# Attention, spectral state-space and mixture-of-experts layers in one fused kernel

A Trainium2 kernel in raw Bass, and a series of changes to it. Each change is traced through the code, then its result is given.

The kernel runs attention, a spectral state-space part and mixture-of-experts layers, with `x` held in SBUF. In `moe` rows are scattered to an expert-ordered DRAM buffer, and `over_slot_tiles` then walks 39 slot tiles, eight steps unrolled, a loop from 8 to 36 by four, and the rest unrolled. The sync engine loads a tile into `xg`, the tensor engine transposes and multiplies it twice through `psX`, `psH` and `psY`, the scalar engine makes `xgT` and applies Silu into `hT`, the vector engine copies `w1`, `target`, `targeti` and `y`, and gpsimd scatters `y` by `targeti`. `xg`, `y`, `target` and `targeti` have four places and the other stages two. Each engine runs its own stream of steps, and between engines only counting semaphores such as `s_x`, `s_h`, `s_m2`, `s_y` and `s_st` order one stage after another.

## The inputs

The reference program's inputs, by name, type and shape:

~~~text
L0_attn_a_x: float32 [4, 512, 128]
L0_attn_a_Wq: float32 [128, 128]
L0_attn_a_bq: float32 [128]
L0_attn_a_Wk: float32 [128, 128]
L0_attn_a_bk: float32 [128]
L0_attn_a_Wv: float32 [128, 128]
L0_attn_a_bv: float32 [128]
L0_attn_a_Wo: float32 [128, 128]
L0_attn_a_bo: float32 [128]
L0_attn_b_norm_g: float32 [128]
L0_attn_b_norm_b: float32 [128]
L0_attn_b_Wconcept: float32 [128, 128]
L0_attn_b_bconcept: float32 [128]
L0_attn_b_Wcg: float32 [128, 128]
L0_attn_b_bcg: float32 [128]
L0_attn_b_Wfg: float32 [64, 128]
L0_attn_b_bfg: float32 [64]
L0_attn_b_Wtg: float32 [1, 128]
L0_attn_b_btg: float32 [1]
L0_attn_b_Wband: float32 [4, 128]
L0_attn_b_bband: float32 [4]
L0_attn_b_Wsp: float32 [128, 128]
L0_attn_b_freq_importance: float32 [64]
L0_attn_b_log_decay: float32 [64]
L0_attn_b_frequencies: float32 [64]
L0_attn_b_dt: float32 [64]
L0_attn_b_Wgate: float32 [128, 128]
L0_attn_b_bgate: float32 [128]
L0_attn_b_Wfs: float32 [128, 128]
L0_attn_b_output_scale: float32 [1]
L0_attn_b_norm2_g: float32 [128]
L0_attn_b_norm2_b: float32 [128]
L0_attn_b_W1: float32 [512, 128]
L0_attn_b_b1: float32 [512]
L0_attn_b_W2: float32 [128, 512]
L0_attn_b_b2: float32 [128]
L0_ffn_W1: float32 [8, 512, 128]
L0_ffn_W2: float32 [8, 128, 512]
L0_ffn_Wr: float32 [8, 128]
~~~

## The kernel

This version passes the check below. Parts that the changes do not touch are left out, as marked.

~~~python
from contextlib import ExitStack
import concourse.bass as bass
import numpy as np
from concourse import mybir
ALU = mybir.AluOpType
ACT = mybir.ActivationFunctionType
AX = mybir.AxisListType
F32 = mybir.dt.float32
BF16 = mybir.dt.bfloat16
I32 = mybir.dt.int32
U32 = mybir.dt.uint32
P = 128
B, S, D = 4, 512, 128
NT = B * S // P
TPB = S // P
EPS = 1e-5
ROUND = 12582912.0
NE, DFF = 8, 512
FT = DFF // P
NSLOT = (2 * NT * P + NE * (P - 1)) // P
GT = TPB
NG = NT // GT
REGION = B * S + P
ROW = D + 1
# ... lines 25 to 33 left out
    def link(self, instruction):
        self.did(instruction)
        self.settle()
def phase_semaphores(nc, ctx, tag):
# ... lines 38 to 41 left out
    def sem(name):
        made.append(nc.alloc_semaphore(f"{tag}_{name}"))
        return made[-1]
    ctx.callback(clear)
    return sem
def bc(ap, n, at):
    shape = list(ap.shape)
    return ap.unsqueeze(at).to_broadcast(shape[:at] + [n] + shape[at:])
def active(tile):
    return not isinstance(tile, int) or 0 <= tile < NSLOT
def later(tile, n):
    return not isinstance(tile, int) or tile >= n
def over_slot_tiles(engine, step, steps=NSLOT + 3):
    for i in range(8):
        step(i, i % 4)
    with engine.Fori(8, 36, 4) as i:
        for u in range(4):
            step(i + u, u)
    for i in range(36, steps):
        step(i, i % 4)
def moe(nc, tag, ps, x, c, mw, pads, xs_dram, ys_dram, s_weights):
    w1t, w2t, wrt = mw["w1"], mw["w2"], mw["wr"]
    with ExitStack() as ctx:
        def sb(name, shape, dt=F32):
            return ctx.enter_context(nc.sbuf_tensor(f"{tag}_{name}", shape, dt))
# ... lines 67 to 84 left out
        sloti = sb("sloti", [P, NT, 2], U32)
        tiles = sb("tiles", [1, NE])
        tiles_upto = sb("tiles_upto", [1, NE])
        pad_start = sb("pad_start", [1, NE], I32)
        passed = sb("passed", [1, NSLOT, NE])
        passed_tiles = sb("passed_tiles", [1, NSLOT, NE])
        eid = sb("eid", [1, NSLOT])
        first_tile = sb("first_tile", [1, NSLOT])
        eoff = sb("eoff", [1, NSLOT], I32)
        roff = sb("roff", [1, NSLOT], I32)
        gap = sb("gap", [P, NT])
        egap = sb("egap", [P, NT])
        gate = sb("gate", [P, 2, NT])
        xg = sb("xg", [P, 4, ROW])
        xgT = sb("xgT", [P, 2, P])
        w1 = sb("w1", [P, 2, DFF])
        hT = sb("hT", [P, 2, DFF])
        y = sb("y", [P, 4, D])
        target = sb("target", [P, 4])
        targeti = sb("targeti", [P, 4], U32)
        ytok = sb("ytok", [P, 2, NT, D])
        s_chain = sem("dve_chain")
        s_mv = sem("moments")
        s_std = sem("std")
        s_number = sem("row_numbers")
        s_xn = sem("xn")
        s_copy = sem("second_rows")
        s_t = sem("xnT_psum")
        s_tc = sem("xnT_copied")
        s_lg = sem("logits")
        s_ch = sem("chosen")
        s_rank = sem("ranks")
        s_total = sem("totals")
        s_gap = sem("gap")
        s_egap = sem("exp_gap")
        s_slot = sem("slots")
        s_off = sem("expert_offsets")
        s_pad = sem("pad_rows_written")
        s_scat = sem("scattered")
        s_xg = [sem(f"xg_loaded{i}") for i in range(4)]
        s_tgt = sem("targets_copied")
        s_x = sem("xgT_psum")
        s_xc = sem("xgT_copied")
        s_m1 = sem("hidden_psum")
        s_h = sem("hidden")
        s_w1 = sem("w1_of_tile")
        s_m2 = sem("y_psum")
        s_y = sem("y_copied")
        s_st = [sem(f"y_scattered{i}") for i in range(4)]
        s_go = sem("scatter_may_start")
        s_res = [[sem(f"results_loaded{k}_{g}") for g in range(NG)] for k in range(2)]
        s_out = sem("combined")
        psX = lambda i: ps[:, i % 2, 0:P]
        psH = lambda i: ps[:, 2 + i % 2, :]
        psY = lambda i: ps[:, 6 + i % 2, 0:D]
        flat = lambda a: a.rearrange("p a b -> p (a b)")
        block = ctx.enter_context(nc.Block())
        @block.vector
        def _(dve):
            ch = Chain(dve, s_chain)
            def moments(g):
                for t in range(g * GT, (g + 1) * GT):
                    ch.did(dve.bn_stats(stats[:, t, :], x[:, t, :]))
                ch.settle()
                for t in range(g * GT, (g + 1) * GT):
                    dve.bn_aggr(mv[:, t, :], stats[:, t, :]).then_inc(s_mv, 1)
            def normalize(g):
                dve.wait_ge(s_std, g + 1)
                ch.link(dve.reciprocal(rstd[:, g * GT:(g + 1) * GT], std[:, g * GT:(g + 1) * GT]))
                for t in range(g * GT, (g + 1) * GT):
# ... lines 155 to 206 left out
                                      bc(c["slot_tile"][0:1, :], NE, 2), ALU.is_le))
            ch.did(dve.tensor_reduce(eid[:, :], passed[:, :, :], AX.X, ALU.add))
            ch.link(dve.tensor_tensor(passed_tiles[:, :, :], passed[:, :, :], bc(tiles[:, :], NSLOT, 1), ALU.mult))
            dve.tensor_scalar(eoff[:, :], eid[:, :], float(NE - 1), float(DFF), ALU.min, ALU.mult).then_inc(s_off, 1)
            ch.link(dve.tensor_reduce(first_tile[:, :], passed_tiles[:, :, :], AX.X, ALU.add))
            ch.link(dve.tensor_tensor(first_tile[:, :], c["slot_tile"][0:1, :], first_tile[:, :], ALU.subtract))
            ch.link(dve.tensor_scalar(eid[:, :], eid[:, :], float(REGION), None, ALU.mult))
            dve.scalar_tensor_tensor(roff[:, :], first_tile[:, :], float(P), eid[:, :],
                                     ALU.mult, ALU.add).then_inc(s_off, 1)
            dve.tensor_tensor(gap[:, :], top[:, 1, :], top[:, 0, :], ALU.subtract).then_inc(s_gap, 1)
            dve.wait_ge(s_egap, 1)
            ch.link(dve.tensor_scalar(gap[:, :], egap[:, :], 1.0, None, ALU.add))
            ch.link(dve.reciprocal(gate[:, 0, :], gap[:, :]))
            ch.link(dve.tensor_tensor(gate[:, 1, :], gate[:, 0, :], egap[:, :], ALU.mult))
            def step(i, u):
                j = i
                if active(j):
                    w = dve.value_load(eoff[0:1, bass.ds(j, 1)], min_val=0, max_val=(NE - 1) * DFF)
                    if later(j, 2):
                        dve.wait_ge(s_m1, j - 1)
                    dve.tensor_copy(w1[:, u % 2, :], w1t[:, bass.ds(w, DFF)]).then_inc(s_w1, 1)
                j = i - 1
                if active(j):
                    q = (u - 1) % 4
                    if later(j, 4):
                        dve.wait_ge(s_y, (j - 3) * 2)
                    dve.wait_ge(s_x, j + 1)
                    dve.tensor_copy(target[:, q:q + 1], xg[:, q, D:ROW]).then_inc(s_tgt, 1)
                j = i - 3
                if active(j):
                    q = (u - 3) % 4
                    if later(j, 4):
                        dve.wait_ge(s_st[q], (j - q) * 4)
                    dve.wait_ge(s_tgt, j + 1)
                    dve.tensor_copy(targeti[:, q:q + 1], target[:, q:q + 1]).then_inc(s_y, 1)
                    dve.wait_ge(s_m2, j + 1)
                    dve.tensor_copy(y[:, q, :], psY(u + 1)).then_inc(s_y, 1)
            over_slot_tiles(dve, step)
            for k in range(2):
                for t in range(NT):
                    dve.wait_ge(s_res[k][t // GT], 16)
                    if k:
                        dve.wait_ge(s_out, t + 1)
                    dve.scalar_tensor_tensor(x[:, t, :], ytok[:, k, t, :], gate[:, k, t:t + 1], x[:, t, :],
                                             ALU.mult, ALU.add).then_inc(s_out, 1)
        @block.scalar
        def _(act):
            def deviation(g):
                act.wait_ge(s_mv, (g + 1) * GT)
                act.activation(std[:, g * GT:(g + 1) * GT], mv[:, g * GT:(g + 1) * GT, 1], ACT.Sqrt,
# ... lines 257 to 264 left out
                if g + 2 < NG:
                    deviation(g + 2)
            act.wait_ge(s_gap, 1)
            act.activation(egap[:, :], gap[:, :], ACT.Exp).then_inc(s_egap, 1)
            def step(i, u):
                j = i
                if active(j):
                    act.wait_ge(s_x, j + 1)
                    if later(j, 2):
                        act.wait_ge(s_m1, j - 1)
                    act.activation(xgT[:, u % 2, :], psX(u), ACT.Copy).then_inc(s_xc, 1)
                j = i - 1
                if active(j):
                    act.wait_ge(s_m1, j + 1)
                    if later(j, 2):
                        act.wait_ge(s_m2, j - 1)
                    act.activation(hT[:, (u + 1) % 2, :], psH(u + 1), ACT.Silu).then_inc(s_h, 1)
            over_slot_tiles(act, step)
        @block.tensor
        def _(pe):
            pe.wait_ge(s_weights, 48)
            def transposed(g):
                pe.wait_ge(s_xn, GT * g + GT)
                if g >= 2:
                    pe.wait_ge(s_tc, g - 1)
                for t in range(GT):
                    mm = pe.transpose(ps[:, g % 2, t * P:(t + 1) * P], rows[:, 0, GT * g + t, 0:D], c["ident"][:, :])
                mm.then_inc(s_t, 1)
            def logits(g):
                pe.wait_ge(s_tc, g + 1)
                for t in range(GT):
                    mm = pe.matmul(ps[:, 2 + g % 2, t * NE:(t + 1) * NE], xnT[:, g % 2, t * P:(t + 1) * P],
                                   wrt[:, :], start=True, stop=True)
                mm.then_inc(s_lg, 1)
            def ranks(g):
                pe.wait_ge(s_ch, g + 1)
                out = ps[:, 4 + g % 2, 0:GT * NE]
                pe.matmul(out, c["before_bf"][:, :], flat(chosen[:, g * GT:(g + 1) * GT, :]), start=True, stop=False)
                pe.matmul(out, c["ones_bf"][:, :], flat(before[:, g * GT:(g + 1) * GT, :]), start=False,
                          stop=True).then_inc(s_rank, 1)
            transposed(0)
            logits(0)
            transposed(1)
            for g in range(NG):
                if g + 1 < NG:
                    logits(g + 1)
                ranks(g)
                if g + 2 < NG:
                    transposed(g + 2)
            pe.matmul(ps[:, 6, 0:NE], c["ones_bf"][:, :], before[:, NT, :], start=True, stop=True).then_inc(s_total, 1)
            pe.wait_ge(s_off, 3)
            pe.wait_ge(s_slot, NG)
            def step(i, u):
                j = i
                if active(j):
                    pe.wait_ge(s_xg[u], (j - u) * 4 + 16)
                    if later(j, 2):
                        pe.wait_ge(s_xc, j - 1)
                    pe.transpose(psX(u), xg[:, u, 0:D], c["ident"][:, :]).then_inc(s_x, 1)
                j = i - 1
                if active(j):
                    pe.wait_ge(s_xc, j + 1)
                    pe.wait_ge(s_w1, j + 1)
                    if later(j, 2):
                        pe.wait_ge(s_h, j - 1)
                    for f in range(FT):
                        mm = pe.matmul(psH(u + 1)[:, f * P:(f + 1) * P], w1[:, (u + 1) % 2, f * P:(f + 1) * P],
                                       xgT[:, (u + 1) % 2, :], start=True, stop=True)
                    mm.then_inc(s_m1, 1)
                j = i - 2
                if active(j):
                    w = pe.value_load(eoff[0:1, bass.ds(j, 1)], min_val=0, max_val=(NE - 1) * DFF)
                    pe.wait_ge(s_h, j + 1)
                    if later(j, 2):
                        pe.wait_ge(s_y, (j - 1) * 2)
                    for f in range(FT):
                        mm = pe.matmul(psY(u), hT[:, u % 2, f * P:(f + 1) * P],
                                       w2t[:, bass.ds(w + f * P, P)], start=(f == 0), stop=(f == FT - 1))
                    mm.then_inc(s_m2, 1)
            over_slot_tiles(pe, step)
        @block.sync
        def _(sp):
            sp.dma_start(xs_dram[NE * REGION:NE * REGION + NE * P, :], pads[NE * P:2 * NE * P, :]).then_inc(s_pad, 16)
            sp.wait_ge(s_off, 1)
            for e in range(NE):
                r = sp.value_load(pad_start[0:1, e:e + 1], min_val=e * REGION, max_val=(e + 1) * REGION - P)
                sp.dma_start(xs_dram[bass.ds(r, P), :], pads[e * P:(e + 1) * P, :]).then_inc(s_pad, 16)
            sp.wait_ge(s_off, 3)
            sp.wait_ge(s_pad, 16 * (NE + 1))
            sp.wait_ge(s_scat, 16 * 2 * NT)
            def step(i, u):
                if not active(i):
                    return
                r = sp.value_load(roff[0:1, bass.ds(i, 1)], min_val=0, max_val=NE * REGION + (NE - 1) * P)
                if later(i, 4):
                    sp.wait_ge(s_tgt, i - 3)
                sp.dma_start(xg[:, u, :], xs_dram[bass.ds(r, P), :]).then_inc(s_xg[u], 16)
            over_slot_tiles(sp, step)
            for q in range(4):
                sp.wait_ge(s_st[q], 16 * ((NSLOT - q + 3) // 4))
            for k in range(2):
                for g in range(NG):
                    r0 = k * NT * P + g * GT * P
                    sp.dma_start(ytok[:, k, g * GT:(g + 1) * GT, :],
                                 ys_dram[r0:r0 + GT * P, :].rearrange("(t p) d -> p t d", p=P)).then_inc(s_res[k][g], 16)
        @block.gpsimd
        def _(pool):
            pool.tensor_copy(rows[:, :, :, D:ROW].rearrange("p k t o -> p (k t o)"), c["row_number"][:, :]).then_inc(s_number, 1)
            pool.wait_ge(s_number, 1)
            for g in range(NG):
                pool.wait_ge(s_slot, g + 1)
                for k in range(2):
                    if k:
                        pool.wait_ge(s_copy, g + 1)
                    else:
                        pool.wait_ge(s_xn, (g + 1) * GT)
                    for t in range(g * GT, (g + 1) * GT):
                        pool.indirect_dma_start(xs_dram[:, :], bass.IndirectOffsetOnAxis(sloti[:, t, k:k + 1], 0),
                                                rows[:, k, t, :], None).then_inc(s_scat, 16)
            def step(i, u):
                j = i - 4
                if active(j):
                    pool.wait_ge(s_y, (j + 1) * 2)
                    pool.sem_inc(s_go, 1)
                    pool.indirect_dma_start(ys_dram[:, :], bass.IndirectOffsetOnAxis(targeti[:, u:u + 1], 0),
                                            y[:, u, :], None).then_inc(s_st[u], 16)
            over_slot_tiles(pool, step, NSLOT + 4)
NH, DH = 16, 8
HG = 4
UNITS = B * NH // HG
GROUPS = NH // HG
KROWS = 128
MROW = 9 * DH
MASKED = -1e30
WIDTH = [S - P * k for k in range(TPB)]
def attention_prepare(nc, ps, x, c, w, parts_dram, hatq, hatk, vall, s_hat):
    with ExitStack() as ctx:
        def sb(name, shape, dt=F32):
            return ctx.enter_context(nc.sbuf_tensor(f"ap_{name}", shape, dt))
# ... lines 404 to 460 left out
        def _(act):
            act.wait_ge(s_mv, NT)
            act.activation(std[:, :], mv[:, :, 1], ACT.Sqrt, bias=c["eps"][:, 0:1]).then_inc(s_std, 1)
            def copy_xnT(b):
                act.wait_ge(s_t, b + 1)
                if b >= 2:
                    act.wait_ge(s_pr, 5 * (b - 1))
                act.activation(xnT[:, b % 2, :], ps[:, b % 2, :], ACT.Copy).then_inc(s_tc, 1)
            copy_xnT(0)
            for b in range(B):
                if b + 1 < B:
                    copy_xnT(b + 1)
                if b >= 2:
                    act.wait_ge(s_store[b % 2], 32 * (b // 2))
                for k in range(2):
                    act.wait_ge(s_full, 2 * b + k + 1)
                    act.activation(part[:, b % 2, k, 0, :], full[:, b % 2, k, :], ACT.Copy).then_inc(s_p0, 1)
                for k in range(2):
                    act.wait_ge(s_r1, 2 * b + k + 1)
                    act.activation(part[:, b % 2, k, 1, :], rest[:, k, :], ACT.Copy).then_inc(s_p1, 1)
        @block.gpsimd
        def _(pool):
            for b in range(B):
                for k in range(2):
                    pool.wait_ge(s_rot, 4 * b + 2 * k + 2)
                    if b >= 2:
                        pool.wait_ge(s_p0, 2 * (b - 2) + k + 1)
                        pool.wait_ge(s_r1, 2 * (b - 2) + k + 1)
                    pool.tensor_tensor(full[:, b % 2, k, :], rot[:, k, 0, :], rot[:, k, 1, :], ALU.add).then_inc(s_full, 1)
                if b >= 2:
                    pool.wait_ge(s_store[b % 2], 32 * (b // 2))
                for k in range(2):
                    pool.wait_ge(s_p1, 2 * b + k + 1)
                    pool.wait_ge(s_r1, 2 * b + k + 1)
                    pool.tensor_tensor(part[:, b % 2, k, 2, :], rest[:, k, :], part[:, b % 2, k, 1, :],
                                       ALU.subtract).then_inc(s_p2, 1)
                pool.wait_ge(s_xn, TPB * (b + 1))
                pool.tensor_tensor(x[:, b * TPB:(b + 1) * TPB, :], x[:, b * TPB:(b + 1) * TPB, :],
                                   bc(w["bo"][:, :], TPB, 1), ALU.add).then_inc(s_bo, 1)
        @block.tensor
        def _(pe):
            def transposed(b):
# ... lines 503 to 505 left out
                for t in range(TPB):
                    mm = pe.transpose(ps[:, b % 2, t * P:(t + 1) * P], xn[:, b % 2, t, :], c["ident"][:, :])
                mm.then_inc(s_t, 1)
            transposed(0)
            for b in range(B):
# ... lines 511 to 513 left out
                for m in range(4):
                    if b:
                        pe.wait_ge(s_rot, 4 * (b - 1) + m + 1)
                    pe.matmul(ps[:, 2 + m, :], w["wqk"][:, m * P:(m + 1) * P], xnT[:, b % 2, :],
                              start=True, stop=True).then_inc(s_pr, 1)
                if b >= 2:
                    pe.wait_ge(s_v, b - 1)
                for t in range(TPB):
                    mm = pe.matmul(ps[:, 6 + b % 2, t * P:(t + 1) * P], xnT[:, b % 2, t * P:(t + 1) * P],
                                   w["wv"][:, :], start=True, stop=True)
                mm.then_inc(s_pr, 1)
        @block.sync
        def _(sp):
            for par in range(2):
                for hat, name in ((hatq, "zero_rows"), (hatk, "one_rows")):
                    sp.dma_start(hat[MROW:KROWS, par, :, :], bc(c[name][:, :], NH, 1)).then_inc(s_hat["fill"], 16)
            for b in range(B):
                for k in range(2):
                    sp.wait_ge(s_p2, 2 * b + k + 1)
                    sp.dma_start(parts_dram[b, k].rearrange("i p t -> p i t"),
                                 part[:, b % 2, k, :, :]).then_inc(s_store[b % 2], 16)
                sp.wait_ge(s_store[b % 2], 32 * (b // 2 + 1))
                if b == 0:
                    load_hats(sp, b, parts_dram, hatq, hatk, s_hat)
# ... lines 538 to 544 left out
def attention(nc, ps, x, c, w, parts_dram, hatq, hatk, vall, s_hat):
    with ExitStack() as ctx:
        def sb(name, shape, dt=F32):
            return ctx.enter_context(nc.sbuf_tensor(f"at_{name}", shape, dt))
# ... lines 549 to 563 left out
        s_zr = [sem("rows_zeroed0"), sem("rows_zeroed1")]
        bankA = lambda k: ps[:, k % 2, :]
        chunkB = lambda k: ps[:, 2 + 2 * (k % 2):4 + 2 * (k % 2), :]
        bankO, bankM = ps[:, 6, :], ps[:, 7, :]
        block = ctx.enter_context(nc.Block())
        A_CHUNKS = [[(h, 3, 0)] for h in range(4)] + [[(h, 2, 0), (h, 0, 384)] for h in range(4)] \
            + [[(h, 1, 0), (h + 1, 1, 256)] for h in (0, 2)]
        B_CHUNKS = [[(h, 0, 0, 0), (h, 1, 1, 0), (h, 3, 1, 384)] for h in range(4)] \
            + [[(h, 2, h // 2, 256 * (h % 2)) for h in range(4)]]
        PLACE = {(h, k): (n, S * bank + col) for n, ch in enumerate(B_CHUNKS) for h, k, bank, col in ch}
# ... lines 574 to 576 left out
        TAIL = {(1, 1): 0, (1, 2): 1, (1, 3): 2, (1, 4): 3, (2, 1): 4, (2, 2): 5}
        @block.tensor
        def _(pe):
            def a_chunk(u, k):
# ... lines 581 to 587 left out
                for h, t, col in A_CHUNKS[k]:
                    hh = HG * g + h
                    pe.matmul(bankA(n)[:, col:col + (t + 1) * P], hatq[0:KROWS, b % 2, hh, t * P:(t + 1) * P],
                              hatk[0:KROWS, b % 2, hh, 0:(t + 1) * P], start=True, stop=True)
                    mm = pe.matmul(bankA(n)[:, col + t * P:col + (t + 1) * P], c["ident_bf"][:, :],
                                   c["mask_q_bf"][:, :], start=False, stop=True, skip_group_check=True)
                mm.then_inc(s_a, 1)
            def b_chunk(u, k):
# ... lines 596 to 600 left out
                for h, t, bank, col in B_CHUNKS[k]:
                    hh = HG * g + h
                    mm = pe.matmul(chunkB(n)[:, bank, col:col + WIDTH[t]], hatk[0:KROWS, b % 2, hh, t * P:(t + 1) * P],
                              hatq[0:KROWS, b % 2, hh, t * P:S], start=True, stop=True)
                mm.then_inc(s_b, 1)
            def pv(u, t):
# ... lines 607 to 614 left out
                for h in range(HG):
                    chunk, col = PLACE[h, t]
                    mm = pe.matmul(bankO[32 * h:32 * h + 32, t * P:S], vext[:, t, HG * g + h, :],
                                   pt[:, u % 2, chunk, col:col + WIDTH[t]],
                                   start=(t == 0), stop=(t == TPB - 1), skip_group_check=True)
                if t == TPB - 1:
                    mm.then_inc(s_pv, 1)
# ... lines 622 to 632 left out
            def tail(b, r):
# ... lines 634 to 639 left out
                for t in range(TPB):
                    dst = bankM[:, t * P:(t + 1) * P]
                    if r < 4:
                        mm = pe.transpose(dst, oT[:, t, r * P:(r + 1) * P], c["ident"][:, :])
                    elif r == 4:
                        mm = pe.transpose(dst, on[:, t, :], c["ident"][:, :])
                    else:
                        mm = pe.matmul(dst, onT[:, t * P:(t + 1) * P], w["wo"][:, :], start=True, stop=True)
                mm.then_inc(s_tt, 1)
            pe.wait_ge(s_fill, 2)
# ... lines 650 to 750 left out
        def _(act):
            def o_copy(u):
                b, g = u // GROUPS, u % GROUPS
                act.wait_ge(s_pv, u + 1)
                if g == 0 and b:
                    act.wait_ge(s_tt, 6 * (b - 1) + 4)
                act.activation(oT[:, g, :], bankO, ACT.Copy).then_inc(s_oc, 1)
            for u in range(UNITS):
                for k in range(5):
                    n = 5 * u + k
                    act.wait_ge(s_b, n + 1)
                    if k == 0 and u >= 2:
                        act.wait_ge(s_pv, u - 1)
                    act.activation(pt[:, u % 2, k, :], chunkB(n).rearrange("p a b -> p (a b)"), ACT.Exp).then_inc(s_e, 1)
                    if k == 4 and u:
                        o_copy(u - 1)
            o_copy(UNITS - 1)
        @block.gpsimd
        def _(pool):
            for u in range(UNITS):
                pool.wait_ge(s_e, 5 * (u + 1))
                for t in range(TPB):
                    chunk, col = PLACE[0, t]
                    if t == 2:
                        own = pt[:, u % 2, chunk, :].rearrange("p (h q) -> p h q", h=HG)[:, :, 0:P]
                    else:
                        own = pt[:, u % 2, 0:HG, col:col + P]
                    pool.affine_select(out=own, in_=own, compare_op=ALU.is_ge, fill=0.0, base=0,
                                       pattern=[[0, HG], [1, P]], channel_multiplier=-1).then_inc(s_causal, 1)
        @block.sync
        def _(sp):
            load_hats(sp, 1, parts_dram, hatq, hatk, s_hat)
            for u in range(UNITS):
                b, g = u // GROUPS, u % GROUPS
                if g == 2 and b + 1 in range(2, B):
                    sp.wait_ge(s_b, 5 * GROUPS * b)
                    sp.dma_start(hatq[MROW:MROW + 2, (b + 1) % 2, :, :], bc(c["zero_rows"][0:2, :], NH, 1)).then_inc(s_zr[(b + 1) % 2], 16)
                    load_hats(sp, b + 1, parts_dram, hatq, hatk, s_hat)
                sp.wait_ge(s_mc, u + 1)
                for i in range(2):
                    sp.dma_start(hatq[MROW + i:MROW + i + 1, b % 2, HG * g:HG * (g + 1), :],
                                 mT[HG * i:HG * (i + 1), :]).then_inc(s_md, 16)
NF, NB = 64, 4
NFFT = 2 * S
R4 = 4
HALF = S // 2
KT = HALF // P
COLS = 2 * B * NF
TWO_PI = 2 * np.pi
TWO_PI_HI = 6.28125
PI_BELOW = 3.1415925
# ... lines 802 to 825 left out
def ssm_project(nc, ps, x, c, w, xi, xh, cp, gate, U, K):
    with ExitStack() as ctx:
        def sb(name, shape, dt=F32):
            return ctx.enter_context(nc.sbuf_tensor(f"sp_{name}", shape, dt))
# ... lines 830 to 849 left out
        PROJ = [("fg", 2), ("band", 3), ("tg", 4), ("sp", 5), ("concept", 6), ("cg", 7), ("gate", 2)]
# ... lines 851 to 937 left out
        def _(pool):
            pool.wait_ge(s_wave, 1)
            for b in range(B):
                pool.wait_ge(s_k1, b + 1)
                if b >= 2:
                    pool.wait_ge(s_kt, b - 1)
                pool.tensor_tensor(kT[:, b % 2, :], k1[:, :], wave[:, :], ALU.mult).then_inc(s_k, 1)
        @block.tensor
        def _(pe):
            def transposed(b):
# ... lines 948 to 950 left out
                for t in range(TPB):
                    mm = pe.transpose(ps[:, b % 2, t * P:(t + 1) * P], xh[:, b * TPB + t, :], c["ident"][:, :])
                mm.then_inc(s_t, 1)
            def by_token(b):
                for bank, s, ready, src in ((3, s_ut, s_u, uT), (4, s_kt, s_k, kT)):
                    pe.wait_ge(ready, b + 1)
                    pe.wait_ge(s_sig, 5 * b + 3)
                    for t in range(TPB):
                        mm = pe.transpose(ps[:, bank, t * P:(t + 1) * P], src[:, b % 2, t * P:(t + 1) * P],
                                          c["ident"][:, :])
                    mm.then_inc(s, 1)
            transposed(0)
            for b in range(B):
# ... lines 964 to 966 left out
                for m, (_, bank) in enumerate(PROJ):
# ... lines 968 to 979 left out
                    pe.matmul(ps[:, bank, :], w["wproj"][:, m * P:(m + 1) * P], xnT[:, b % 2, :],
                              start=True, stop=True).then_inc(s_pr, 1)
                by_token(b)
def ssm_convolve(nc, ps, w, U, K, spec, tables_loaded):
    with ExitStack() as ctx:
        def sb(name, shape, dt=F32):
            return ctx.enter_context(nc.sbuf_tensor(f"cv_{name}", shape, dt))
        sem = phase_semaphores(nc, ctx, "cv")
        H = COLS // 2
# ... lines 989 to 991 left out
        Y = sb("Y", [P, 4, COLS])
# ... lines 993 to 996 left out
        s_f = sem("transformed")
        s_uf, s_pr, s_y = sem("uf_copied"), sem("products"), sem("Y")
        s_z, s_zc, s_cb, s_sp = sem("inverse"), sem("inverse_copied"), sem("combined"), sem("spectral")
        ORDER = (0, 2, 1, 3)
        flat = lambda a, t: a[:, t, :, :, :].rearrange("p c b n -> p (c b n)")
        bankU = lambda n: ps[:, n % 2, :]
        bankK = lambda n: ps[:, 2 + n % 2, :]
        bankZ = lambda q, mt: ps[:, 4 + 2 * (q % 2) + mt, :]
        block = ctx.enter_context(nc.Block())
        def folds(eng, k, src):
# ... lines 1007 to 1020 left out
        def _(dve):
# ... lines 1022 to 1024 left out
            def multiply(n):
                dve.wait_ge(s_f, 2 * n + 2)
                dve.wait_ge(s_uf, n + 1)
                if n >= 2:
                    dve.wait_ge(s_y, 2 * (n - 1))
                u, k, p = uf[:, n % 2, :], bankK(n), prod[:, n % 2, :, :]
                for half in range(2):
# ... lines 1032 to 1052 left out
        def _(pool):
# ... lines 1054 to 1056 left out
            for n in range(R4 * KT):
# ... lines 1058 to 1060 left out
                p, y = prod[:, n % 2, :, :], Y[:, n % 4, :]
                pool.tensor_tensor(y[:, 0:H], p[:, 0, 0:H], p[:, 1, 0:H], ALU.subtract).then_inc(s_y, 1)
                pool.tensor_tensor(y[:, H:COLS], p[:, 0, H:COLS], p[:, 1, H:COLS], ALU.add).then_inc(s_y, 1)
                if n in (1, 3):
                    next(step)
            pool.wait_ge(s_cb, 8)
            for mt in range(KT):
                part = lambda a, cc: a[:, mt, cc * H:(cc + 1) * H].rearrange("p (b n) -> p b n", n=NF)
                to = lambda t, cc: spec[:, t, :, cc, :]
                for cc in range(2):
                    pool.tensor_tensor(to(mt, cc), part(sums[:, 0], cc), part(sums[:, 1], cc), ALU.add)
# ... lines 1072 to 1074 left out
        def _(act):
            def z_copy(q, dst):
                for mt in range(KT):
                    act.wait_ge(s_z, KT * q + mt + 1)
                    act.activation(dst[:, mt, :], bankZ(q, mt), ACT.Copy).then_inc(s_zc, 1)
            for n in range(R4 * KT):
                act.wait_ge(s_f, 2 * n + 1)
                if n >= 2:
                    act.wait_ge(s_pr, n - 1)
                act.activation(uf[:, n % 2, :], bankU(n), ACT.Copy).then_inc(s_uf, 1)
                if n == 3:
                    z_copy(0, even)
                if n == 7:
                    z_copy(2, odd)
        @block.tensor
        def _(pe):
            pe.wait_ge(tables_loaded, 32)
            def transform(q, gt, k):
# ... lines 1093 to 1100 left out
                v = fold[k][:, :, q % 2, :]
                tab = lambda kt, j: w["forward"][:, kt, r, gt, j, :]
                pe.matmul(bank, tab(0, 0), v[:, 0, :], start=True, stop=False)
                for kt in range(KT):
                    pe.matmul(bank[:, 0:H], tab(kt, 1), v[:, kt, H:COLS], start=False, stop=False,
                              skip_group_check=True)
                    pe.matmul(bank[:, H:COLS], tab(kt, 2), v[:, kt, 0:H], start=False, stop=False,
                              skip_group_check=True)
                pe.matmul(bank, tab(1, 0), v[:, 1, :], start=False, stop=True).then_inc(s_f, 1)
            def inverse(q):
                r = ORDER[q]
                pe.wait_ge(s_y, 2 * KT * (q + 1))
                if q == 2:
                    pe.wait_ge(s_zc, KT)
                if q == 3:
                    pe.wait_ge(s_cb, 4)
                for mt in range(KT):
                    bank = bankZ(q, mt)
                    tab = lambda gt, j: w["inverse"][:, gt, r, mt, j, :]
                    y = lambda gt: Y[:, (KT * q + gt) % 4, :]
                    pe.matmul(bank, tab(0, 0), y(0), start=True, stop=False)
                    for gt in range(KT):
                        pe.matmul(bank[:, 0:H], tab(gt, 2), y(gt)[:, H:COLS], start=False, stop=False,
                                  skip_group_check=True)
                        pe.matmul(bank[:, H:COLS], tab(gt, 1), y(gt)[:, 0:H], start=False, stop=False,
                                  skip_group_check=True)
                    pe.matmul(bank, tab(1, 0), y(1), start=False, stop=True).then_inc(s_z, 1)
            for q in range(R4):
                for gt in range(KT):
# ... lines 1130 to 1134 left out
def ssm_output(nc, ps, x, c, w, xi, xh, cp, gate, spec):
    with ExitStack() as ctx:
        def sb(name, shape, dt=F32):
            return ctx.enter_context(nc.sbuf_tensor(f"so_{name}", shape, dt))
# ... lines 1139 to 1143 left out
        xnT = sb("xnT", [P, 2, S])
        hid = sb("hid", [P, 2, FT, S])
        s_ch = sem("dve_chain")
        s_st, s_sc, s_yp, s_ga, s_gt, s_xi = (sem(k) for k in ("specT_psum", "specT_copied", "y_psum", "gated", "gated_psum", "xi"))
        s_t, s_tc, s_h, s_hg, s_o, s_x, s_xs = (sem(k) for k in ("xnT_psum", "xnT", "hidden_psum", "hidden", "out_psum", "x", "x_xi"))
        block = ctx.enter_context(nc.Block())
        @block.vector
        def _(dve):
# ... lines 1152 to 1167 left out
            def affine(b):
                dve.wait_ge(s_t, b + 1)
                if b >= 2:
                    dve.wait_ge(s_h, FT * (b - 1))
                dve.tensor_scalar(xnT[:, b % 2, :], ps[:, b % 2, :], w["norm2_gb"][:, 0:1], w["norm2_gb"][:, 1:2],
                                  ALU.mult, ALU.add).then_inc(s_tc, 1)
# ... lines 1174 to 1182 left out
        def _(pool):
            for b in range(B):
                xb = x[:, b * TPB:(b + 1) * TPB, :]
                pool.wait_ge(s_xi, b + 1)
                pool.tensor_tensor(xb, xb, xi[:, b * TPB:(b + 1) * TPB, :], ALU.add).then_inc(s_xs, 1)
                pool.wait_ge(s_xs, 2 * b + 1)
                pool.tensor_tensor(xb, xb, bc(w["b2"][:, :], TPB, 1), ALU.add).then_inc(s_xs, 1)
        @block.scalar
        def _(act):
            for b in range(B):
                act.wait_ge(s_st, b + 1)
                if b >= 2:
                    act.wait_ge(s_yp, b - 1)
                act.activation(specT[:, b % 2, :], ps[:, b % 2, :], ACT.Copy).then_inc(s_sc, 1)
            ln.root(act, c["eps"])
            for b in range(B):
                for f in range(FT):
                    act.wait_ge(s_h, FT * b + f + 1)
                    if b >= 2 and f == 0:
                        act.wait_ge(s_o, b - 1)
                    act.activation(hid[:, b % 2, f, :], ps[:, 2 + f, :], ACT.Gelu, bias=w["b1"][:, f:f + 1]).then_inc(s_hg, 1)
        @block.tensor
        def _(pe):
            def spectral(b):
                if b >= 2:
                    pe.wait_ge(s_sc, b - 1)
                for t in range(TPB):
                    mm = pe.transpose(ps[:, b % 2, t * P:(t + 1) * P], spec[:, t, b, :, :].rearrange("p c n -> p (c n)"), c["ident"][:, :])
                mm.then_inc(s_st, 1)
            def project(b):
                pe.wait_ge(s_sc, b + 1)
                if b >= 2:
                    pe.wait_ge(s_ga, b - 1)
                pe.matmul(ps[:, 2 + b % 2, :], w["wfs"][:, :], specT[:, b % 2, :], start=True, stop=True).then_inc(s_yp, 1)
            def by_token(b):
                pe.wait_ge(s_ga, b + 1)
                if b >= 2:
                    pe.wait_ge(s_xi, b - 1)
                for t in range(TPB):
                    mm = pe.transpose(ps[:, 4 + b % 2, t * P:(t + 1) * P], gated[:, b % 2, t * P:(t + 1) * P],
                                      c["ident"][:, :])
                mm.then_inc(s_gt, 1)
            spectral(0)
# ... lines 1226 to 1230 left out
            def transposed(b):
# ... lines 1232 to 1234 left out
                for t in range(TPB):
                    mm = pe.transpose(ps[:, b % 2, t * P:(t + 1) * P], xh[:, b * TPB + t, :], c["ident"][:, :])
                mm.then_inc(s_t, 1)
            def hidden(b):
                pe.wait_ge(s_tc, b + 1)
                for f in range(FT):
                    if b:
                        pe.wait_ge(s_hg, FT * (b - 1) + f + 1)
                    pe.matmul(ps[:, 2 + f, :], w["w1"][:, f * P:(f + 1) * P], xnT[:, b % 2, :],
                              start=True, stop=True).then_inc(s_h, 1)
            def out(b):
                pe.wait_ge(s_hg, FT * (b + 1))
                if b >= 2:
                    pe.wait_ge(s_x, b - 1)
# ... lines 1249 to 1278 left out
def place_constants(nc, ctx, dram):
    c = {k: ctx.enter_context(nc.sbuf_tensor(f"c_{k}", list(v.shape), F32)) for k, v in dram.items()}
    for name, shape, dt in (("eps", [P, 1], F32), ("one", [P, NE], F32), ("zero", [P, D], F32),
                            ("ones_bf", [P, P], BF16), ("before_bf", [P, P], BF16), ("ident_bf", [P, P], BF16),
                            ("mask_q_bf", [P, P], BF16), ("zero_rows", [KROWS - MROW, S], BF16), ("one_rows", [KROWS - MROW, S], BF16)):
        c[name] = ctx.enter_context(nc.sbuf_tensor(f"c_{name}", shape, dt))
    s_const = ctx.enter_context(nc.semaphore("constants_loaded"))
    def load(block):
        @block.scalar
        def _(act):
            for k, v in dram.items():
                act.dma_start(c[k][:, :], v).then_inc(s_const, 16)
        @block.vector
        def _(dve):
            dve.memset(c["eps"][:, :], EPS)
            dve.memset(c["one"][:, :], 1.0)
            dve.memset(c["zero"][:, :], 0.0)
            dve.memset(c["ones_bf"][:, :], 1.0)
            dve.wait_ge(s_const, 16 * len(dram))
            dve.tensor_copy(c["before_bf"][:, :], c["before"][:, :])
            dve.memset(c["zero_rows"][:, :], 0.0)
            dve.memset(c["one_rows"][:, :], 1.0)
            for k in ("ident", "mask_q"):
                dve.tensor_copy(c[k + "_bf"][:, :], c[k][:, :])
# ... lines 1303 to 1356 left out
def ssm(nc, ps, x, c, dram):
    with ExitStack() as ctx:
        def sb(name, shape, dt=F32):
            return ctx.enter_context(nc.sbuf_tensor(f"sm_{name}", shape, dt))
# ... lines 1361 to 1363 left out
        s_tab = ctx.enter_context(nc.semaphore("sm_tables_loaded"))
        s_w = ctx.enter_context(nc.semaphore("sm_weights_loaded"))
        U, K = sb("U", [P, TPB, 2, B, NF]), sb("K", [P, TPB, 2, B, NF])
# ... lines 1367 to 1369 left out
            def _(sp):
                small = [k for k in dram if k not in ("forward", "inverse")]
                for k in small:
                    sp.dma_start(w[k][tuple([slice(None)] * len(dram[k].shape))], dram[k]).then_inc(s_w, 16)
                sp.wait_ge(s_w, 16 * len(small))
                for k in ("forward", "inverse"):
                    sp.dma_start(w[k][tuple([slice(None)] * len(dram[k].shape))], dram[k]).then_inc(s_tab, 16)
# ... lines 1377 to 1400 left out
def whole(nc, x_dram, out_dram, pads, consts, att, ssm_w, moe_w):
    whole_of = lambda t: t[tuple([slice(None)] * len(t.shape))]
    with ExitStack() as ctx:
        ps = ctx.enter_context(nc.psum_tensor("ps", [P, 8, S], F32))
        x = ctx.enter_context(nc.sbuf_tensor("x", [P, NT, D], F32))
        mw = {k: ctx.enter_context(nc.sbuf_tensor(f"moe_{k}", list(v.shape), F32)) for k, v in moe_w.items()}
        c, load = place_constants(nc, ctx, consts)
        s_x = ctx.enter_context(nc.semaphore("x_loaded"))
        s_mw = ctx.enter_context(nc.semaphore("moe_weights_loaded"))
        s_out = ctx.enter_context(nc.semaphore("out_stored"))
        xs = nc.dram_tensor("expert_rows", [NE * (REGION + P), ROW], F32, kind="Internal").ap()
        ys = nc.dram_tensor("expert_results", [2 * (NT + NE) * P, D], F32, kind="Internal").ap()
        parts = nc.dram_tensor("parts", [B, 2, 3, P, S], BF16, kind="Internal").ap()
        x_rows = x_dram.rearrange("b (t p) d -> p (b t) d", p=P)
        out_rows = out_dram.rearrange("b (t p) d -> p (b t) d", p=P)
        with ExitStack() as actx:
            w = {k: actx.enter_context(nc.sbuf_tensor(f"w_{k}", list(v.shape), F32)) for k, v in att.items()}
            hatq = actx.enter_context(nc.sbuf_tensor("hatq", [KROWS, 2, NH, S], BF16))
            hatk = actx.enter_context(nc.sbuf_tensor("hatk", [KROWS, 2, NH, S], BF16))
            vall = actx.enter_context(nc.sbuf_tensor("vall", [P, NT, D], F32))
            s_hat = {k: actx.enter_context(nc.semaphore(f"hat_{k}")) for k in (0, 1, "fill")}
            with nc.Block() as block:
                @block.sync
                def _(sp):
                    sp.dma_start(x[:, :, :], x_rows).then_inc(s_x, 16)
                    for k, v in w.items():
                        sp.dma_start(whole_of(v), att[k]).then_inc(s_x, 16)
                    for k, v in mw.items():
                        sp.dma_start(whole_of(v), moe_w[k]).then_inc(s_mw, 16)
                    sp.wait_ge(s_x, 16 * (1 + len(w)))
# ... lines 1431 to 1438 left out
            def _(sp):
                sp.dma_start(out_rows, x[:, :, :]).then_inc(s_out, 16)
                sp.wait_ge(s_out, 16)
def kernel(**inputs):
# ... lines 1443 to 1447 left out
    for g, members in groups.items():
        aps[g] = {}
        for k, a in members.items():
            arrays[f"{g}_{k}_dram"] = a
            aps[g][k] = nc.dram_tensor(f"{g}_{k}_dram", a.shape, F32, kind="ExternalInput").ap()
    arrays["x_dram"] = np.ascontiguousarray(inputs["L0_attn_a_x"])
    x = nc.dram_tensor("x_dram", [B, S, D], F32, kind="ExternalInput").ap()
    out = nc.dram_tensor("out_dram", [B, S, D], F32, kind="ExternalOutput").ap()
    arrays["pad_rows_dram"] = pad_rows()
    pads = nc.dram_tensor("pad_rows_dram", [2 * NE * P, ROW], F32, kind="ExternalInput").ap()
# ... lines 1458 to 1461 left out
~~~

## The check

Each version is built for the chip and then run in the instruction-level simulator with its race detector on. The run must end, and the outputs must be finite and agree with the reference within bounds. A version can fail by a data race (a PSUM bank conflict among them), a semaphore race, a deadlock, NaN or inf, wrong values, a read of memory that it has not written, or a refusal by the build. The simulator fills memory that was never written with NaN and refuses most reads of bytes that still belong to an earlier tile.

## Change 1, to the kernel above

~~~diff
--- before.py
+++ after.py
@@ -97,7 +97,7 @@
         gate = sb("gate", [P, 2, NT])
         xg = sb("xg", [P, 4, ROW])
         xgT = sb("xgT", [P, 2, P])
-        w1 = sb("w1", [P, 2, DFF])
+        h = sb("h", [P, 2, DFF])
         hT = sb("hT", [P, 2, DFF])
         y = sb("y", [P, 4, D])
         target = sb("target", [P, 4])
@@ -127,15 +127,16 @@
         s_xc = sem("xgT_copied")
         s_m1 = sem("hidden_psum")
         s_h = sem("hidden")
-        s_w1 = sem("w1_of_tile")
+        s_ht = sem("hiddenT_psum")
+        s_htc = sem("hiddenT_copied")
         s_m2 = sem("y_psum")
         s_y = sem("y_copied")
         s_st = [sem(f"y_scattered{i}") for i in range(4)]
-        s_go = sem("scatter_may_start")
         s_res = [[sem(f"results_loaded{k}_{g}") for g in range(NG)] for k in range(2)]
         s_out = sem("combined")
         psX = lambda i: ps[:, i % 2, 0:P]
         psH = lambda i: ps[:, 2 + i % 2, :]
+        psHT = lambda i: ps[:, 4 + i % 2, :]
         psY = lambda i: ps[:, 6 + i % 2, 0:D]
         flat = lambda a: a.rearrange("p a b -> p (a b)")
         block = ctx.enter_context(nc.Block())
@@ -219,26 +220,24 @@
             ch.link(dve.reciprocal(gate[:, 0, :], gap[:, :]))
             ch.link(dve.tensor_tensor(gate[:, 1, :], gate[:, 0, :], egap[:, :], ALU.mult))
             def step(i, u):
-                j = i
-                if active(j):
-                    w = dve.value_load(eoff[0:1, bass.ds(j, 1)], min_val=0, max_val=(NE - 1) * DFF)
-                    if later(j, 2):
-                        dve.wait_ge(s_m1, j - 1)
-                    dve.tensor_copy(w1[:, u % 2, :], w1t[:, bass.ds(w, DFF)]).then_inc(s_w1, 1)
                 j = i - 1
                 if active(j):
                     q = (u - 1) % 4
-                    if later(j, 4):
-                        dve.wait_ge(s_y, (j - 3) * 2)
                     dve.wait_ge(s_x, j + 1)
                     dve.tensor_copy(target[:, q:q + 1], xg[:, q, D:ROW]).then_inc(s_tgt, 1)
+                j = i - 2
+                if active(j):
+                    dve.wait_ge(s_ht, j + 1)
+                    if later(j, 2):
+                        dve.wait_ge(s_m2, j - 1)
+                    dve.tensor_copy(hT[:, u % 2, :], psHT(u)).then_inc(s_htc, 1)
                 j = i - 3
                 if active(j):
                     q = (u - 3) % 4
                     if later(j, 4):
                         dve.wait_ge(s_st[q], (j - q) * 4)
                     dve.wait_ge(s_tgt, j + 1)
-                    dve.tensor_copy(targeti[:, q:q + 1], target[:, q:q + 1]).then_inc(s_y, 1)
+                    dve.tensor_copy(targeti[:, q:q + 1], target[:, q:q + 1])
                     dve.wait_ge(s_m2, j + 1)
                     dve.tensor_copy(y[:, q, :], psY(u + 1)).then_inc(s_y, 1)
             over_slot_tiles(dve, step)
@@ -277,8 +276,8 @@
                 if active(j):
                     act.wait_ge(s_m1, j + 1)
                     if later(j, 2):
-                        act.wait_ge(s_m2, j - 1)
-                    act.activation(hT[:, (u + 1) % 2, :], psH(u + 1), ACT.Silu).then_inc(s_h, 1)
+                        act.wait_ge(s_ht, j - 1)
+                    act.activation(h[:, (u + 1) % 2, :], psH(u + 1), ACT.Silu).then_inc(s_h, 1)
             over_slot_tiles(act, step)
         @block.tensor
         def _(pe):
@@ -323,22 +322,29 @@
                     pe.transpose(psX(u), xg[:, u, 0:D], c["ident"][:, :]).then_inc(s_x, 1)
                 j = i - 1
                 if active(j):
+                    w = pe.value_load(eoff[0:1, bass.ds(j, 1)], min_val=0, max_val=(NE - 1) * DFF)
                     pe.wait_ge(s_xc, j + 1)
-                    pe.wait_ge(s_w1, j + 1)
                     if later(j, 2):
                         pe.wait_ge(s_h, j - 1)
-                    for f in range(FT):
-                        mm = pe.matmul(psH(u + 1)[:, f * P:(f + 1) * P], w1[:, (u + 1) % 2, f * P:(f + 1) * P],
-                                       xgT[:, (u + 1) % 2, :], start=True, stop=True)
-                    mm.then_inc(s_m1, 1)
+                    pe.matmul(psH(u + 1), xgT[:, (u + 1) % 2, :], w1t[:, bass.ds(w, DFF)],
+                              start=True, stop=True).then_inc(s_m1, 1)
                 j = i - 2
                 if active(j):
-                    w = pe.value_load(eoff[0:1, bass.ds(j, 1)], min_val=0, max_val=(NE - 1) * DFF)
                     pe.wait_ge(s_h, j + 1)
                     if later(j, 2):
-                        pe.wait_ge(s_y, (j - 1) * 2)
+                        pe.wait_ge(s_htc, j - 1)
                     for f in range(FT):
-                        mm = pe.matmul(psY(u), hT[:, u % 2, f * P:(f + 1) * P],
+                        mm = pe.transpose(psHT(u)[:, f * P:(f + 1) * P], h[:, u % 2, f * P:(f + 1) * P],
+                                          c["ident"][:, :])
+                    mm.then_inc(s_ht, 1)
+                j = i - 3
+                if active(j):
+                    w = pe.value_load(eoff[0:1, bass.ds(j, 1)], min_val=0, max_val=(NE - 1) * DFF)
+                    pe.wait_ge(s_htc, j + 1)
+                    if later(j, 2):
+                        pe.wait_ge(s_y, j - 1)
+                    for f in range(FT):
+                        mm = pe.matmul(psY(u + 1), hT[:, (u + 1) % 2, f * P:(f + 1) * P],
                                        w2t[:, bass.ds(w + f * P, P)], start=(f == 0), stop=(f == FT - 1))
                     mm.then_inc(s_m2, 1)
             over_slot_tiles(pe, step)
@@ -384,8 +390,7 @@
             def step(i, u):
                 j = i - 4
                 if active(j):
-                    pool.wait_ge(s_y, (j + 1) * 2)
-                    pool.sem_inc(s_go, 1)
+                    pool.wait_ge(s_y, j + 1)
                     pool.indirect_dma_start(ys_dram[:, :], bass.IndirectOffsetOnAxis(targeti[:, u:u + 1], 0),
                                             y[:, u, :], None).then_inc(s_st[u], 16)
             over_slot_tiles(pool, step, NSLOT + 4)
~~~

The change multiplies by w1t directly, transposes the hidden rows through psHT into hT, drops w1 and s_go, counts s_y once per tile, and removes the s_y wait before the target copy. Two things are to be checked: whether each target column is overwritten only after the targeti copy has read it, and whether an s_y count of j + 1 guarantees targeti as well as y to the scatter.

The targeti copy of tile 0 reads column 0 of `target` at i = 3, and the target copy of tile 4 writes that column at i = 5. The vector stream at i = 3 is target of tile 2, hT of tile 1, targeti and y of tile 0. At i = 4 the four copies serve tiles 3, 2, 1 and 1. The targeti copy carries no increment, and the write waits only on `dve.wait_ge(s_x, j + 1)`, a tensor transpose.

The furthest earlier wait is s_m2 of 2, before the y copy of tile 1. That matmul waited for s_htc of 2, given by hT of tile 1, one instruction ahead of the read. No wait covers the read.

The y copy of tile j makes s_y j + 1, and targeti stands directly ahead of it in the FIFO, so the scatter is served. The Trainium skill (VectorE: DVE Perf Modes) reports a stale same-engine read after a write gone with one instruction between. Here a write follows a read with five instructions between, a case that the page does not measure; the race detector asks for a wait, and none is there.

Verdict: it fails with a data race.

Result: the version failed with a data race.

~~~text
RaceCondition: Single-core race (core 0)
WRITE(moe0_target) without proper synchronization with prior op READ(moe0_target) which is DVE instruction #567, but this WRITE is only synchronized with DVE instructions through #566.
Prior Instruction I-3405 : DVE TensorCopy wait:S[moe0_targets_copied]>=1 out=[dt.uint32@moe0_targeti_set:[[4, 128], [1, 1]]] in=[dt.float32@moe0_target_set:[[4, 128], [1, 1]]] 
Current Instruction I-3418 : DVE TensorCopy wait:S[moe0_xgT_psum]>=5 out=[dt.float32@moe0_target_set:[[4, 128], [1, 1]]] in=[dt.float32@moe0_xg_set+128:[[516, 128], [1, 1]]]  update:S[moe0_targets_copied]++1
~~~

## Change 2, to the kernel above

~~~diff
--- before.py
+++ after.py
@@ -97,7 +97,7 @@
         gate = sb("gate", [P, 2, NT])
         xg = sb("xg", [P, 4, ROW])
         xgT = sb("xgT", [P, 2, P])
-        w1 = sb("w1", [P, 2, DFF])
+        h = sb("h", [P, 2, DFF])
         hT = sb("hT", [P, 2, DFF])
         y = sb("y", [P, 4, D])
         target = sb("target", [P, 4])
@@ -127,15 +127,16 @@
         s_xc = sem("xgT_copied")
         s_m1 = sem("hidden_psum")
         s_h = sem("hidden")
-        s_w1 = sem("w1_of_tile")
+        s_ht = sem("hiddenT_psum")
+        s_htc = sem("hiddenT_copied")
         s_m2 = sem("y_psum")
         s_y = sem("y_copied")
         s_st = [sem(f"y_scattered{i}") for i in range(4)]
-        s_go = sem("scatter_may_start")
         s_res = [[sem(f"results_loaded{k}_{g}") for g in range(NG)] for k in range(2)]
         s_out = sem("combined")
         psX = lambda i: ps[:, i % 2, 0:P]
         psH = lambda i: ps[:, 2 + i % 2, :]
+        psHT = lambda i: ps[:, 4 + i % 2, :]
         psY = lambda i: ps[:, 6 + i % 2, 0:D]
         flat = lambda a: a.rearrange("p a b -> p (a b)")
         block = ctx.enter_context(nc.Block())
@@ -219,12 +220,6 @@
             ch.link(dve.reciprocal(gate[:, 0, :], gap[:, :]))
             ch.link(dve.tensor_tensor(gate[:, 1, :], gate[:, 0, :], egap[:, :], ALU.mult))
             def step(i, u):
-                j = i
-                if active(j):
-                    w = dve.value_load(eoff[0:1, bass.ds(j, 1)], min_val=0, max_val=(NE - 1) * DFF)
-                    if later(j, 2):
-                        dve.wait_ge(s_m1, j - 1)
-                    dve.tensor_copy(w1[:, u % 2, :], w1t[:, bass.ds(w, DFF)]).then_inc(s_w1, 1)
                 j = i - 1
                 if active(j):
                     q = (u - 1) % 4
@@ -232,6 +227,12 @@
                         dve.wait_ge(s_y, (j - 3) * 2)
                     dve.wait_ge(s_x, j + 1)
                     dve.tensor_copy(target[:, q:q + 1], xg[:, q, D:ROW]).then_inc(s_tgt, 1)
+                j = i - 2
+                if active(j):
+                    dve.wait_ge(s_ht, j + 1)
+                    if later(j, 2):
+                        dve.wait_ge(s_m2, j - 1)
+                    dve.tensor_copy(hT[:, u % 2, :], psHT(u)).then_inc(s_htc, 1)
                 j = i - 3
                 if active(j):
                     q = (u - 3) % 4
@@ -277,8 +278,8 @@
                 if active(j):
                     act.wait_ge(s_m1, j + 1)
                     if later(j, 2):
-                        act.wait_ge(s_m2, j - 1)
-                    act.activation(hT[:, (u + 1) % 2, :], psH(u + 1), ACT.Silu).then_inc(s_h, 1)
+                        act.wait_ge(s_ht, j - 1)
+                    act.activation(h[:, (u + 1) % 2, :], psH(u + 1), ACT.Silu).then_inc(s_h, 1)
             over_slot_tiles(act, step)
         @block.tensor
         def _(pe):
@@ -323,22 +324,29 @@
                     pe.transpose(psX(u), xg[:, u, 0:D], c["ident"][:, :]).then_inc(s_x, 1)
                 j = i - 1
                 if active(j):
+                    w = pe.value_load(eoff[0:1, bass.ds(j, 1)], min_val=0, max_val=(NE - 1) * DFF)
                     pe.wait_ge(s_xc, j + 1)
-                    pe.wait_ge(s_w1, j + 1)
                     if later(j, 2):
                         pe.wait_ge(s_h, j - 1)
-                    for f in range(FT):
-                        mm = pe.matmul(psH(u + 1)[:, f * P:(f + 1) * P], w1[:, (u + 1) % 2, f * P:(f + 1) * P],
-                                       xgT[:, (u + 1) % 2, :], start=True, stop=True)
-                    mm.then_inc(s_m1, 1)
+                    pe.matmul(psH(u + 1), xgT[:, (u + 1) % 2, :], w1t[:, bass.ds(w, DFF)],
+                              start=True, stop=True).then_inc(s_m1, 1)
                 j = i - 2
                 if active(j):
+                    pe.wait_ge(s_h, j + 1)
+                    if later(j, 2):
+                        pe.wait_ge(s_htc, j - 1)
+                    for f in range(FT):
+                        mm = pe.transpose(psHT(u)[:, f * P:(f + 1) * P], h[:, u % 2, f * P:(f + 1) * P],
+                                          c["ident"][:, :])
+                    mm.then_inc(s_ht, 1)
+                j = i - 3
+                if active(j):
                     w = pe.value_load(eoff[0:1, bass.ds(j, 1)], min_val=0, max_val=(NE - 1) * DFF)
-                    pe.wait_ge(s_h, j + 1)
+                    pe.wait_ge(s_htc, j + 1)
                     if later(j, 2):
                         pe.wait_ge(s_y, (j - 1) * 2)
                     for f in range(FT):
-                        mm = pe.matmul(psY(u), hT[:, u % 2, f * P:(f + 1) * P],
+                        mm = pe.matmul(psY(u + 1), hT[:, (u + 1) % 2, f * P:(f + 1) * P],
                                        w2t[:, bass.ds(w + f * P, P)], start=(f == 0), stop=(f == FT - 1))
                     mm.then_inc(s_m2, 1)
             over_slot_tiles(pe, step)
@@ -385,7 +393,6 @@
                 j = i - 4
                 if active(j):
                     pool.wait_ge(s_y, (j + 1) * 2)
-                    pool.sem_inc(s_go, 1)
                     pool.indirect_dma_start(ys_dram[:, :], bass.IndirectOffsetOnAxis(targeti[:, u:u + 1], 0),
                                             y[:, u, :], None).then_inc(s_st[u], 16)
             over_slot_tiles(pool, step, NSLOT + 4)
~~~

The change multiplies by w1t directly, transposes the hidden rows through psHT, has the vector engine copy them into hT, drops w1 and s_go, and runs the second matmul one step later. Two things are to be checked: whether the waits on s_ht, s_htc, s_m2 and s_y can all be met in each engine's order, and whether h, hT, psHT and psY are reused only after their last reader.

At step i the tensor engine needs s_xc of tile i - 1 and s_h of tile i - 2 from scalar step i - 1, s_htc of tile i - 3 from vector step i - 1, and s_y through tile i - 5 from vector step i - 2. Vector step i needs s_ht of tile i - 2 and s_m2 of tile i - 3, both from tensor step i. Its own `dve.wait_ge(s_y, (j - 3) * 2)` asks for 2(i - 4), and 2(i - 3) increments already stand ahead in its stream. Scalar step i needs s_ht only through tile i - 3, from tensor step i - 1. No circle forms.

Every pair alternates by the parity of j. Silu waits for s_ht of j - 1, so the transposes of tile j - 2 have read that half of `h`. The transposes wait for s_htc of j - 1, freeing `psHT`. The hT copy waits for s_m2 of j - 1, freeing `hT`. `pe.wait_ge(s_y, (j - 1) * 2)` covers the y copy of tile j - 2, freeing `psY`. At i = j + 3, `(u + 1) % 2` equals j % 2, the half written at i = j + 2.

Verdict: it passes the check.

Result: the version passed the check.

## Change 3, on top of change 2

~~~diff
--- before.py
+++ after.py
@@ -239,7 +239,7 @@
                     if later(j, 4):
                         dve.wait_ge(s_st[q], (j - q) * 4)
                     dve.wait_ge(s_tgt, j + 1)
-                    dve.tensor_copy(targeti[:, q:q + 1], target[:, q:q + 1]).then_inc(s_y, 1)
+                    dve.tensor_copy(targeti[:, q:q + 1], target[:, q:q + 1])
                     dve.wait_ge(s_m2, j + 1)
                     dve.tensor_copy(y[:, q, :], psY(u + 1)).then_inc(s_y, 1)
             over_slot_tiles(dve, step)
~~~

The change removes the s_y increment from the targeti copy and leaves every wait on s_y as it was. Two things are to be checked: whether s_y still reaches the counts that the vector, tensor and gpsimd engines wait for, and whether the targeti column is complete when the indirect scatter reads it.

Only the y copy increments s_y now, once per tile. Before `dve.wait_ge(s_y, (j - 3) * 2)` for tile j, the vector stream holds the y copies of tiles 0 to j - 3, which is j - 2 increments. Tile 4 asks for 2 and has 2. Tile 5, at i = 6, asks for 4 and has 3, from tiles 0, 1 and 2. The fourth is the y copy of tile 3, later in that same step, so the vector engine waits for itself.

The others then stop. The tensor engine's `pe.wait_ge(s_y, (j - 1) * 2)` for tile 3 asks for 4. Gpsimd's `pool.wait_ge(s_y, (j + 1) * 2)` for tile 1 asks for 4. The sync engine's load of tile 9 needs the sixth target copy, the one held back, and the scalar engine needs the transpose of tile 7, behind the stopped matmul.

The targeti column is not what breaks: the scatter of tile 0 asks for 2, given by the y copy of tile 1, well behind targeti of tile 0. The engines remain parked for good.

Verdict: it deadlocks.

Result: the version deadlocked.

~~~text
DeadlockException: Deadlock detected!
simulate(): machine quiescent with 5 timeline(s) still parked — deadlock:
  Core 0: DVE waits for an instruction of its own.
  The program has branches, so an instruction said to be still to come may never run.
  Core 0: DVE is stuck at I-3428 (EventSemaphore, just before kernel.py:229): moe0_y_copied (Sem137) is 3 and must be >= 4. DVE I-3436 (TensorCopy, kernel.py:244) would add 1, but comes 5 instructions after this wait, on the same engine; 11 more instructions would add to it.
  Core 0: SP is stuck at I-9156 (FusedRegOps, just before kernel.py:369): moe0_targets_copied (Sem129) is 5 and must be >= 6. DVE I-3429 (TensorCopy, kernel.py:229) would add 1, but comes 1 instruction after I-3428, where DVE is stuck; 9 more instructions would add to it.
[cut]
~~~

## Change 4, on top of change 2

~~~diff
--- before.py
+++ after.py
@@ -344,7 +344,7 @@
                     w = pe.value_load(eoff[0:1, bass.ds(j, 1)], min_val=0, max_val=(NE - 1) * DFF)
                     pe.wait_ge(s_htc, j + 1)
                     if later(j, 2):
-                        pe.wait_ge(s_y, (j - 1) * 2)
+                        pe.wait_ge(s_y, j - 1)
                     for f in range(FT):
                         mm = pe.matmul(psY(u + 1), hT[:, (u + 1) % 2, f * P:(f + 1) * P],
                                        w2t[:, bass.ds(w + f * P, P)], start=(f == 0), stop=(f == FT - 1))
~~~

The change lowers the tensor engine's s_y wait before the second matmul from (j - 1) * 2 to j - 1, while s_y still rises twice per tile. Two things are to be checked: whether the y copy of tile j - 2 has read psY(u + 1) before the matmul overwrites it, and whether the s_htc wait, with the vector engine's program order, places that copy ahead of the matmul.

The increments of s_y come in the order targeti 0, y 0, targeti 1, y 1. For tile 2 the lowered wait asks for 1, which is targeti of tile 0; for tile 5 it asks for 4, which is y of tile 1. The matmul of tile j overwrites bank 6 + j % 2, last read by the y copy of tile j - 2 at vector step j + 1. The s_y wait alone does not cover that copy, and being lower than before, it can always be met.

`pe.wait_ge(s_htc, j + 1)` stands directly ahead. Its last increment comes from the hT copy of tile j at vector step j + 2. The vector stream there runs: y copy of tile j - 2, target copy of tile j + 1, hT copy of tile j. The Trainium skill (PSUM — Partial Sum Buffer) states that VectorE's queue is strict FIFO and that an increment attached to an engine instruction fires on its completion. The matmul of every tile from 2 on therefore starts behind the read of its bank, and `psY(u + 1)` is free.

Verdict: it passes the check.

Result: the version passed the check.

## Change 5, on top of change 2

~~~diff
--- before.py
+++ after.py
@@ -392,7 +392,7 @@
             def step(i, u):
                 j = i - 4
                 if active(j):
-                    pool.wait_ge(s_y, (j + 1) * 2)
+                    pool.wait_ge(s_y, j + 1)
                     pool.indirect_dma_start(ys_dram[:, :], bass.IndirectOffsetOnAxis(targeti[:, u:u + 1], 0),
                                             y[:, u, :], None).then_inc(s_st[u], 16)
             over_slot_tiles(pool, step, NSLOT + 4)
~~~

The change lowers the gpsimd engine's s_y wait before the scatter from (j + 1) * 2 to j + 1, while s_y still rises twice per tile. Two things are to be checked: whether y[:, u, :] holds tile j's result before indirect_dma_start reads it, and whether targeti[:, u:u + 1] holds tile j's rows before the same DMA reads it.

For tile j the vector engine runs the targeti copy, then `dve.wait_ge(s_m2, j + 1)`, then the y copy, and each copy adds 1 to s_y. The sequence of counts is 1 for targeti 0, 2 for y 0, 3 for targeti 1, 4 for y 1. The scatter of tile 0 now waits for `pool.wait_ge(s_y, j + 1)` with j = 0, a count of 1. That can be reached before the y copy of tile 0 has passed its s_m2 wait. The y copy has no wait towards the scatter either, because `later(j, 4)` is false for tile 0 and the s_st wait is not built. The DMA's read of `y[:, 0, :]` and the copy's write of it are unordered, so the DMA can send rows that do not yet hold the result.

The targeti column of tile 0 is sound, since count 1 is its own copy. From tile 1 it is not: the scatter asks for 2, while targeti of tile 1 gives 3. That second fault belongs to the next scatter, so the race on `y` at tile 0 is met first.

Verdict: it fails with a data race.

Result: the version failed with a data race.

~~~text
RaceCondition: Single-core race (core 0)
WRITE(moe0_y) without proper synchronization with prior op READ(moe0_y) that updates moe0_y_scattered0 to 16, but this WRITE only waited on moe0_y_scattered0 >= 0. The prior op is SDMA packets on SWDGE queue 0 (qPoolDynamic) engines 0,1,2,3,4,5,6,7,8,9,10,11,12,13,14,15 (#32 on engine 0).
Prior Instruction I-5330 :  PL DMACopy out=[dt.float32@expert_results_set:[[128, 6144], [1, 128]]] in=[dt.float32@moe0_y_set:[[512, 128], [1, 128]], dt.uint32@moe0_targeti_set:[[4, 128], [1, 1]], R[Pool_last_index_5328]] queue=qPoolDynamic mode=Copy oob_is_err=True cce_op=AluOpType.bypass single_packet=False ant_dge_precooked=False  update:S[moe0_y_scattered0]+=16
[cut]
~~~

## Change 6, to the kernel above

~~~diff
--- before.py
+++ after.py
@@ -338,7 +338,7 @@
                     if later(j, 2):
                         pe.wait_ge(s_y, (j - 1) * 2)
                     for f in range(FT):
-                        mm = pe.matmul(psY(u), hT[:, u % 2, f * P:(f + 1) * P],
+                        mm = pe.matmul(psY(u + 1), hT[:, (u + 1) % 2, f * P:(f + 1) * P],
                                        w2t[:, bass.ds(w + f * P, P)], start=(f == 0), stop=(f == FT - 1))
                     mm.then_inc(s_m2, 1)
             over_slot_tiles(pe, step)
@@ -385,7 +385,6 @@
                 j = i - 4
                 if active(j):
                     pool.wait_ge(s_y, (j + 1) * 2)
-                    pool.sem_inc(s_go, 1)
                     pool.indirect_dma_start(ys_dram[:, :], bass.IndirectOffsetOnAxis(targeti[:, u:u + 1], 0),
                                             y[:, u, :], None).then_inc(s_st[u], 16)
             over_slot_tiles(pool, step, NSLOT + 4)
~~~

The change makes the second matmul, still run for j = i - 2, use psY(u + 1) and the (u + 1) % 2 half of hT, and removes the increment of s_go. Two things are to be checked: whether that hT half is the one that the Silu activation wrote for tile j, and whether that psY bank is the one that the vector engine copies to y for tile j.

The scalar engine writes tile j at i = j + 1 into `hT[:, (u + 1) % 2, :]`, which is half j % 2. The second matmul of tile j runs at i = j + 2, where `(u + 1) % 2` is the other half. Tile 0 at i = 2 therefore reads half 1, which belongs to tile 1. Its only wait is `pe.wait_ge(s_h, j + 1)`, a count of 1, given by the Silu of tile 0 into half 0. The Silu of tile 1 waits for s_m1 of 2, raised by the first matmuls of tile 1 just ahead in this same tensor step, and no line makes the second matmul wait for it. It reads bytes of `hT` that this phase has not written, which the check refuses.

The bank is wrong too. The y copy of tile 0 at i = 3 reads `psY(u + 1)`, bank 6, while the matmul at i = 2 now writes bank 7. That copy waits for s_m2 of 1, which follows the matmuls, so the unwritten half is met first. The dropped s_go increment has no printed waiter.

Verdict: it reads memory that it has not written, or goes out of bounds.

Result: the version read memory that it had not written, or went out of bounds.

~~~text
RuntimeError: Attempt to read data for sbuf tensor moe0_hT (id: 88) accessed memory that's potentially conflicting with
  - hatq (line 1417, 
~~~
